# A change to a kernel

A Trainium2 kernel in raw Bass. Each change is traced through the code before it is run; then its result is given, and at the end why.

## The inputs

From the reference program:

~~~python
kernel_name = 'mk_macaron_d2_jaxref_r8_44bf91'
~~~

The reference program's inputs, by name, type and shape:

~~~text
L0_attn_x: float32 [8, 512, 128]
L0_attn_qkv_w: float32 [384, 128]
L0_attn_proj_w: float32 [128, 128]
L0_attn_alpha_log: float32 [16]
L0_attn_beta_log: float32 [16]
L0_ffn_router_w: float32 [8, 128]
L0_ffn_w1_all: float32 [8, 128, 128]
L0_ffn_w2_all: float32 [8, 128, 128]
L1_attn_in_proj_weight: float32 [384, 128]
L1_attn_in_proj_bias: float32 [384]
L1_attn_out_proj_weight: float32 [128, 128]
L1_attn_out_proj_bias: float32 [128]
L1_ffn_w_gate: float32 [352, 128]
L1_ffn_w_up: float32 [352, 128]
L1_ffn_w_down: float32 [128, 352]
~~~

## The kernel

This version passes the check below. Parts that the changes do not touch are left out, as marked.

~~~python
import concourse.bass as bass
import concourse.mybir as mybir
from contextlib import ExitStack
F32 = mybir.dt.float32
U32 = mybir.dt.uint32
ACT = mybir.ActivationFunctionType
ALU = mybir.AluOpType
AX = mybir.AxisListType.X
P = 128
B, T, C = 8, 512, 128
TPB = T // P
NT = B * TPB
GROUPS = B
E = 8
H, HD = 16, 8
CH = 32
NCH = P // CH
HQ = CH // HD
# ... lines 19 to 22 left out
ATT_EPS = 1e-6
# ... lines 24 to 27 left out
class Chain:
    def __init__(self, eng, sem):
        self.eng, self.sem, self.base, self.k = eng, sem, 0, 0
    def start(self, base):
        self.base, self.k = base, 0
    def add(self, ins):
        ins.then_inc(self.sem, 1)
        self.k += 1
        return self.k
    def need(self, k):
        self.eng.wait_ge(self.sem, self.base + k)
    def settle(self):
        self.need(self.k)
    def link(self, ins):
        self.add(ins)
        self.settle()
def macaron(nc, x, qkv_w, proj_w, alpha_log, beta_log, router_w, w1, w2,
            in_w, in_b, out_w, out_b, w_gate, w_up, w_down, out):
    with ExitStack() as ctx:
        def sb(name, shape, dt=F32):
            return ctx.enter_context(nc.sbuf_tensor(name, shape, dt))
# ... lines 49 to 51 left out
        ident = sb("ident", [P, P])
        causal = sb("causal", [P, CH])
        headsel = sb("headsel", [P, HQ])
        blockdiag = sb("blockdiag", [P, P])
        headcols = sb("headcols", [P, 3 * H])
# ... lines 57 to 63 stand in the diff
        wT = sb("wT", [P, 8, P])
        rT = sb("rT", [P, E])
        w1_sb = sb("w1_sb", [P, E, P])
        w2_sb = sb("w2_sb", [P, E, C])
        gateT = sb("gateT", [P, FK])
# ... lines 69 to 81 left out
        xnT = sb("xnT", [P, 8 * P])
# ... lines 83 to 92 left out
        shared = sb("shared", [P, 12288])
        def part(start, n, pattern, **dims):
            return shared[:, start:start + n].rearrange(pattern, **dims)
        phi_q = sb("phi_q", [P, T])
        phi_k = sb("phi_k", [P, T])
# ... lines 98 to 107 stand in the diff
        sc = part(3072, 1024, "p (b a h) -> p b a h", b=B, a=B)
        prod = part(4096, 8192, "p (s a f) -> p s a f", s=B, a=B)
        turned = sb("turned", [P, B, P])
        red = sb("red", [P, B, H])
        rec = sb("rec", [P, B, H])
        ffn_work = sb("ffn_work", [P, 5 * TPB * FI + 2 * TPB * C + 128])
        def work(start, n):
            return ffn_work[:, start:start + n]
        def fq_bufs(name, start, n):
            return [work(start, n), work(start + n, n)] + [sb(f"{name}_{b}", [P, n // BLK]) for b in ("max", "s", "r")]
# ... lines 118 to 124 stand in the diff
        def bank(k, *dims):
            n = 1
            for d in dims:
                n *= d
            v = ps[:, k, 0:n]
            if len(dims) == 2:
                v = v.rearrange("p (a b) -> p a b", a=dims[0])
            if len(dims) == 3:
                v = v.rearrange("p (a b c) -> p a b c", a=dims[0], b=dims[1])
            return v
# ... lines 135 to 140 left out
        s_out = sem("s_out")
        s_passed_dve, s_passed_pe, s_passed_pool = sem("s_passed_dve"), sem("s_passed_pe"), sem("s_passed_pool")
        PHASES = ["moe_a", "linatt", "moe_b", "ffn_a", "att", "ffn_b"]
        NAMES = ["dve_chain", "pool_chain", "var_ready", "rstd_ready", "xn_ready",
                 "tr_done", "xnT_ready", "x_done"]
# ... lines 146 to 155 stand in the diff
            "ffn": ["gate_done", "up_done", "silu_ready", "up_ready", "hid_done", "xq_ready",
                    "h_divided", "h_sized", "x_divided", "x_sized", "hq_ready",
                    "htr_done", "hT_ready", "down_done"],
        }
        S = {ph: {n: sem(f"{ph}_{n}") for n in NAMES + MORE[ph.split("_")[0]]} for ph in PHASES}
        wqkvT, projT, inT, woT = wT[:, 0:3, :], wT[:, 3, :], wT[:, 4:7, :], wT[:, 7, :]
        def tile_b(i, j):
            return x_sb[:, ds(i * TPB + j, 1), :].rearrange("p a f -> p (a f)")
        def group_b(i):
            return x_sb[:, ds(i * TPB, TPB), :]
# ... lines 166 to 170 left out
        def known_below(i, n):
            return type(i) is not int or i < n
# ... lines 173 to 181 left out
        def _(sp_q):
# ... lines 183 to 199 left out
            with sp_q.Fori(0, GROUPS) as i:
                sp_q.wait_ge(last["x_done"], i + 1)
                sp_q.dma_start(out[ds(i, 1), :, :].rearrange("a (c p) f -> p (a c) f", p=P),
                               group_b(i)).then_inc(s_out, 16)
            sp_q.wait_ge(s_out, 16 * GROUPS)
        @block.gpsimd
        def _(pool):
            prep = Chain(pool, s_prep_pool)
# ... lines 208 to 212 left out
            pool.sem_inc(s_ident, 1)
            nc.gpsimd.memset(fraw[:, :], 0.0).then_inc(s_fraw0, 1)
            def ln_group(s, i, n):
                pool.wait_ge(s["var_ready"], i + 1)
                pool.sem_inc(s_passed_pool, 1)
                nc.gpsimd.tensor_scalar(vareps[:, 0:n], meanvar[:, 0:n, 1], LN_EPS, None,
                                        ALU.add).then_inc(s["pool_chain"], 1)
                nc.gpsimd.tensor_scalar(negmean[:, 0:n], meanvar[:, 0:n, 0], -1.0, None,
                                        ALU.mult).then_inc(s["pool_chain"], 1)
                pool.wait_ge(s["pool_chain"], 3 * i + 2)
                nc.gpsimd.tensor_tensor(rstd[:, 0:n], vareps[:, 0:n], minus_half[:, 0:n],
                                        ALU.pow).then_inc(s["pool_chain"], 1)
                pool.wait_ge(s["pool_chain"], 3 * i + 3)
                nc.gpsimd.tensor_tensor(shift[:, 0:n], negmean[:, 0:n], rstd[:, 0:n],
                                        ALU.mult).then_inc(s["rstd_ready"], 1)
# ... lines 228 to 245 left out
            bd = blockdiag[:, :].rearrange("p (h d) -> p h d", d=HD)
            one(nc.gpsimd.affine_select(out=bd, in_=bd, compare_op=ALU.is_ge, fill=0.0, base=0,
                                    pattern=[[-HD, H], [0, HD]], channel_multiplier=1))
            one(nc.gpsimd.affine_select(out=bd, in_=bd, compare_op=ALU.is_ge, fill=0.0, base=HD - 1,
                                    pattern=[[HD, H], [0, HD]], channel_multiplier=-1))
            for c in range(NCH):
                v = headsel[CH * c:CH * c + CH, :]
                one(nc.gpsimd.affine_select(out=v, in_=v, compare_op=ALU.is_ge, fill=0.0, base=HD - 1,
                                        pattern=[[HD, HQ]], channel_multiplier=-1))
# ... lines 255 to 261 stand in the diff
                    pool.wait_ge(s["prefix_ready"], i * (TPB * NCH - 2) + k)
# ... lines 263 to 278 stand in the diff
                        pool.wait_ge(s["xn_ready"], i + 1)
                        nc.gpsimd.tensor_tensor(slots_t(i, 0, B), slots_t(i, 0, B),
                                                out_b_all[:, :].unsqueeze(1).to_broadcast([P, B, C]),
                                                ALU.add).then_inc(s["bias_added"], 1)
                    pool.wait_ge(s_par, 64)
                    ln_group(s, 0, B)
                    ln_group(s, 1, B)
                    with pool.Fori(0, TPB - 2) as i:
                        add_bias(i)
                        ln_group(s, i + 2, B)
# ... lines 289 to 295 stand in the diff
            act.dma_start(head_par[:, 0:1], alpha_log.rearrange("(h a) -> h a", a=1).to_broadcast([H, HD])
                          .rearrange("h (d a) -> h d a", a=1)).then_inc(s_head, 16)
            act.dma_start(head_par[:, 1:2], beta_log.rearrange("(h a) -> h a", a=1).to_broadcast([H, HD])
                          .rearrange("h (d a) -> h d a", a=1)).then_inc(s_head, 16)
# ... lines 300 to 304 left out
            act.dma_start(out_b_all[:, :], out_b.rearrange("(a f) -> a f", a=1).to_broadcast([P, C])).then_inc(s_par, 16)
# ... lines 306 to 314 left out
            nc.scalar.activation(rT[:, :], bank(0, E), ACT.Copy).then_inc(s_prep_act, 1)
            act.wait_ge(s_prep_pe, 2)
            nc.scalar.activation(wT[:, 0:4, :], bank(1, 4, P), ACT.Copy).then_inc(s_prep_act, 1)
# ... lines 318 to 320 left out
            nc.scalar.activation(wT[:, 7, :], bank(2, 4, P)[:, 3, :], ACT.Copy).then_inc(s_prep_act, 1)
            def fp4_weights_out():
                act.wait_ge(s_prep_pe, 4)
                nc.scalar.activation(gateT[:, :], bank(3, FK), ACT.Copy).then_inc(s_prep_act, 1)
                act.wait_ge(s_prep_pe, 5)
                nc.scalar.activation(upT[:, :], bank(4, FK), ACT.Copy).then_inc(s_prep_act, 1)
                act.wait_ge(s_prep_pe, 6)
                nc.scalar.activation(downT[:, :, :], bank(5, 3, P), ACT.Copy).then_inc(s_prep_act, 1)
                act.wait_ge(s_const, 1)
                nc.scalar.activation(headcols[:, H:2 * H], blockdiag[:, :].rearrange("p (h d) -> p h d", d=HD)[:, :, 0],
                                     ACT.Copy).then_inc(s_prep_act, 1)
            def normalise(s, i, n, tile, begin=0, into=0):
                act.wait_ge(s["rstd_ready"], i + 1)
                for j in range(begin, n):
                    a = nc.scalar.activation(xn[:, into + j, :], tile(i, j), ACT.Identity,
                                             scale=rstd[:, j:j + 1], bias=shift[:, j:j + 1])
                if n != TPB // 2:
                    a.then_inc(s["xn_ready"], 1)
            def evac_xnT(s, i, side=0):
                act.wait_ge(s["tr_done"], i + 1)
                nc.scalar.activation(xnT[:, T * side:T * side + T], bank(0, T), ACT.Copy).then_inc(s["xnT_ready"], 1)
            def moe(s, nxt, first):
# ... lines 343 to 345 left out
                def body(i, more, side):
                    for e in range(E):
                        act.wait_ge(s["up_done"], i * E + e + 1)
                        nc.scalar.activation(relu_h[:, e % 2, :], bank(2 + e % 2, T), ACT.Relu).then_inc(s["relu_done"], 1)
# ... lines 350 to 354 left out
                        if e in (3, 4):
                            if e == 3:
                                act.wait_ge(s["tr_done"], i + 1)
# ... lines 358 to 366 left out
                if first:
                    normalise(s, 0, TPB, tile_b)
                    evac_xnT(s, 0)
                with act.Fori(0, GROUPS // 2 - 1) as pair:
                    i = 2 * pair
                    body(i, True, 0)
                    body(i + 1, True, 1)
# ... lines 374 to 410 stand in the diff
                def xnT_half(i, k):
                    act.wait_ge(s["tr_done"], 2 * i + k + 1)
                    nc.scalar.activation(xnT[:, T * k:T * k + T], bank(k, T), ACT.Copy).then_inc(s["xnT_ready"], 1)
                def take(i, n, dst, a):
                    act.wait_ge(s["lin_done"], 6 * i + n + 1)
                    half = dst[:, 4 * (n % 2):4 * (n % 2) + 4, :]
# ... lines 417 to 431 left out
                def scores_half(i, k):
                    act.wait_ge(s["score_done"], 2 * i + k + 1)
                    nc.scalar.activation(turned[:, 4 * k:4 * k + 4, :], bank(6 + k, 4, P),
                                         ACT.Copy).then_inc(s["scT_ready"], 1)
# ... lines 436 to 439 left out
                def ahead(i):
                    act.wait_ge(s["tr_done"], 2 * i)
                    normalise(s, i, B, tile_t)
# ... lines 443 to 468 left out
            def ffn(s, first):
# ... lines 470 to 474 left out
                def silu_up(i, j):
# ... lines 476 to 480 left out
                    nc.scalar.activation(up_sb[:, j, :], bank(3 + j % 2, FI), ACT.Copy).then_inc(s["up_ready"], 1)
                def hidden_T(i, j):
                    act.wait_ge(s["htr_done"], i * TPB + j + 1)
                    nc.scalar.activation(hqT[:, j % 2, :, :], bank(5 + j % 2, 3, P), ACT.Copy).then_inc(s["hT_ready"], 1)
                def body(i, ahead, last):
                    if ahead:
                        act.wait_ge(s["tr_done"], i + 2)
# ... lines 488 to 523 left out
        def _(dve):
            prep = Chain(dve, s_prep_dve)
            def blocks(a):
                return a.rearrange("p (k w) -> p k w", w=BLK)
            class Fp4:
# ... lines 529 to 548 left out
                def divide(self):
                    self.ch.need(self.t)
                    nc.vector.tensor_tensor(blocks(self.v), self.src3, self.wide(self.rs),
                                            ALU.mult).then_inc(self.divided, 1)
# ... lines 553 to 555 left out
                def unbias(self):
                    self.ch.need(self.t)
                    self.t = self.ch.add(nc.vector.scalar_tensor_tensor(self.v, self.m, MAGIC, self.v, ALU.max,
                                                                        ALU.subtract))
                def rescale(self):
                    self.ch.need(self.t)
                    nc.vector.tensor_tensor(self.dst3, blocks(self.v), self.wide(self.sl), ALU.mult).then_inc(self.last, 1)
# ... lines 563 to 581 stand in the diff
            def ln_moments(s, ch, n):
                ch.settle()
                dve.sem_inc(s_passed_dve, 1)
                for j in range(n):
                    ch.add(nc.vector.bn_aggr(meanvar[:, j, :], stats[:, j, :]))
                ch.settle()
                dve.sem_inc(s["var_ready"], 1)
            def ln_stats(s, ch, i, n, tile):
                ln_sums(ch, i, range(n), tile)
                ln_moments(s, ch, n)
            def moe(s, nxt, first):
                ch = Chain(dve, s["dve_chain"])
                def gating(i, between):
# ... lines 595 to 613 left out
                    ahead = ch.add(nc.vector.tensor_scalar(df, df, 0.0, None, ALU.is_gt))
# ... lines 615 to 626 left out
                def body(i, more, ahead):
# ... lines 628 to 636 left out
                    for e in range(E):
# ... lines 638 to 642 left out
                        if e == 5 and more:
                            dve.wait_ge(s["xn_ready"], i + 2)
# ... lines 645 to 648 left out
                        if e == 5 and not more:
                            dve.wait_ge(nxt["xn_ready"], 1)
# ... lines 651 to 658 left out
                dve.sem_inc(s["out_free"], 4)
                if first:
                    dve.wait_ge(s_x0, 16)
                    ln_stats(s, ch, 0, TPB, tile_b)
                    dve.wait_ge(s_x, 16 * (B - 1))
# ... lines 664 to 669 stand in the diff
                    ch.start(i * PER["moe"] + pre)
                    body(i, True, True)
                    assert ch.k == PER["moe"], ("moe", ch.k)
                ch.start((GROUPS - 2) * PER["moe"] + pre)
                body(GROUPS - 2, True, False)
                body(GROUPS - 1, False, False)
# ... lines 676 to 764 stand in the diff
                ln_stats(nxt, ch, 1, TPB, tile_b)
                residual(GROUPS - 1)
                dve.wait_ge(s["x_done"], GROUPS)
            def att(s, nxt):
                ch = Chain(dve, s["dve_chain"])
                def qk(i, b):
# ... lines 771 to 773 left out
                    nc.vector.tensor_tensor(prod[:, b, :, :], kT[:, :, :],
                                            qT[:, b, :].unsqueeze(1).to_broadcast([P, B, P]),
                                            ALU.mult).then_inc(s["qk_ready"], 1)
                def less_max(i, k):
                    dve.wait_ge(s["sc_turned"], 2 * i + k + 1)
                    scores = bank(4 + k, 4, B, H)
# ... lines 780 to 784 left out
                def normal(i, k):
                    dve.wait_ge(s["exp_ready"], 2 * i + k + 1)
                    half, r = sc[:, 4 * k:4 * k + 4, :, :], rec[:, 4 * k:4 * k + 4, :]
# ... lines 788 to 790 left out
                def pv(i, b):
                    if b == 0:
                        dve.wait_ge(s["lin_ready"], 6 * i + 6)
                    dve.wait_ge(s["score_done"], 2 * i + b // 4 + 1)
                    nc.vector.tensor_tensor(prod[:, b, :, :].rearrange("p a (h d) -> p a h d", h=H),
                                            v_att[:, :, :].rearrange("p a (h d) -> p a h d", h=H),
                                            sc[:, b, :, :].unsqueeze(3).to_broadcast([P, B, H, HD]),
                                            ALU.mult).then_inc(s["pv_ready"], 1)
                def residual(i, k):
                    dve.wait_ge(s["proj_done"], 2 * i + k + 1)
                    dve.wait_ge(s["bias_added"], i + 1)
                    nc.vector.tensor_tensor(slots_t(i, 4 * k, 4), bank(k, 4, C), slots_t(i, 4 * k, 4),
                                            ALU.add).then_inc(s["out_free"], 1)
                def body(i, more, ahead2):
                    less_max(i, 0)
                    if ahead2:
                        dve.wait_ge(s["xn_ready"], i + 2)
# ... lines 808 to 823 left out
                dve.sem_inc(s["out_free"], 2)
# ... lines 825 to 827 left out
                dve.wait_ge(s["xn_ready"], 1)
# ... lines 829 to 831 left out
                pre = ch.k
# ... lines 833 to 840 left out
            def ffn(s, first):
                ch = Chain(dve, s["dve_chain"])
                hflat = hid[:, :, :].rearrange("p j f -> p (j f)")
                def residual(i):
                    dve.wait_ge(s["down_done"], i * TPB + TPB)
                    nc.vector.scalar_tensor_tensor(group_b(i), bank(7, TPB, C), 0.5, group_b(i),
                                                   ALU.mult, ALU.add).then_inc(s["x_done"], 1)
# ... lines 848 to 852 left out
                def x_alone(i):
                    dve.wait_ge(s["xn_ready"], i + 1)
# ... lines 855 to 898 left out
                pre = ch.k
# ... lines 900 to 910 left out
                if first:
                    dve.wait_ge(s["x_done"], GROUPS - 1)
                    ln_sums(ch, 0, range(B - 1), tile_t)
                residual(GROUPS - 1)
                dve.wait_ge(s["x_done"], GROUPS)
# ... lines 916 to 922 left out
        def _(pe):
            pe.wait_ge(s_ident, 1)
            pe.wait_ge(s_w, 80)
            nc.tensor.transpose(bank(0, E), rraw[:, :], ident[0:E, 0:E]).then_inc(s_prep_pe, 1)
# ... lines 927 to 932 left out
            def fp4_weights_turned():
                pe.wait_ge(s_fq, 1)
                pe.wait_ge(S["moe_b"]["out_free"], 4 + E * (GROUPS - 1) + 6)
# ... lines 936 to 941 left out
            def mm(o, a, b, start=True, stop=True, **kw):
                return nc.tensor.matmul(o, a, b, start=start, stop=stop, **kw)
            def tok(j):
                return xnT[:, P * j:P * j + P]
            def transposes(s, i):
                pe.wait_ge(s["xn_ready"], i + 1)
                for j in range(TPB):
                    t = nc.tensor.transpose(bank(0, TPB, P)[:, j, :], xn[:, j, :], ident[:, :])
                t.then_inc(s["tr_done"], 1)
            def moe(s, nxt, first):
# ... lines 952 to 956 left out
                def up(i, e, side):
                    if e >= 2:
                        pe.wait_ge(s["relu_done"], i * E + e - 1)
                    mm(bank(2 + e % 2, T), w1_sb[:, e, :], xnT[:, T * side:T * side + T]).then_inc(s["up_done"], 1)
# ... lines 961 to 980 left out
                pe.sem_inc(s["down_done"], 2)
                if first:
                    transposes(s, 0)
                else:
                    pe.wait_ge(S["linatt"]["x_done"], GROUPS)
                router(0, 0)
                up(0, 0, 0)
                with pe.Fori(0, GROUPS // 2 - 1) as pair:
                    i = 2 * pair
                    body(i, True, 0)
                    body(i + 1, True, 1)
                body(GROUPS - 2, True, 0)
                body(GROUPS - 1, False, 1)
# ... lines 994 to 1088 stand in the diff
                    if type(i) is not int:
                        pe.wait_ge(s["out_free"], 2 * i)
                    for k in range(2):
                        for j in range(4):
                            t = nc.tensor.transpose(bank(k, 4, P)[:, j, :], xn[:, 4 * k + j, :], ident[:, :])
                        t.then_inc(s["tr_done"], 1)
# ... lines 1095 to 1097 left out
                def make_qk(i):
                    for n in range(4):
# ... lines 1100 to 1102 left out
                        mm(bank(2 + n % 2, T), inT[:, 1 - n // 2, :],
                           xnT[:, T * (n % 2):T * (n % 2) + T]).then_inc(s["lin_done"], 1)
# ... lines 1105 to 1110 left out
                def score(i, k):
# ... lines 1112 to 1118 left out
                    t.then_inc(s["score_done"], 1)
# ... lines 1120 to 1130 left out
                def project_out(i, k):
                    pe.wait_ge(s["ctxT_ready"], 2 * i + k + 1)
                    for j in range(4):
                        t = mm(bank(k, 4, C)[:, j, :], turned[:, 4 * k + j, :], woT)
                    t.then_inc(s["proj_done"], 1)
# ... lines 1136 to 1151 left out
                pe.sem_inc(s["ctx_done"], B)
# ... lines 1153 to 1158 left out
            def ffn(s, first):
                def gate_up(i):
                    pe.wait_ge(s["xnT_ready"], i + 1)
                    for j in range(TPB):
                        if j >= 2:
                            pe.wait_ge(s["silu_ready"], i * TPB + j - 1)
                        mm(bank(1 + j % 2, FI), tok(j), gateT[:, 0:FI]).then_inc(s["gate_done"], 1)
                        if j >= 2:
                            pe.wait_ge(s["up_ready"], i * TPB + j - 1)
                        mm(bank(3 + j % 2, FI), tok(j), upT[:, 0:FI]).then_inc(s["up_done"], 1)
# ... lines 1169 to 1209 left out
PER = {"moe": 21, "linatt": 8, "att": 24, "ffn": 20}
# ... lines 1211 to 1228 left out
~~~

## The check

Each version is built for the chip and then run in the instruction-level simulator with its race detector on. The run must end, and the outputs must be finite and agree with the reference within bounds. A version can fail by a data race, a semaphore race, a deadlock, NaN or inf, wrong values, a read of memory that it has not written, or a refusal by the build. The simulator fills memory that was never written with NaN and refuses most reads of bytes that still belong to an earlier tile.

## Change 1, to the kernel above

~~~diff
--- before.py
+++ after.py
@@ -57,7 +57,6 @@
         tiebreak = sb("tiebreak", [P, E, E])
         minus_half = sb("minus_half", [P, 8])
         pos = sb("pos", [P, T])
-        rden = sb("rden", [P, HQ, T])
         wraw = sb("wraw", [P, 8, P])
         rraw = sb("rraw", [E, C])
         fraw = sb("fraw", [P, 6 * P + FK])
@@ -98,10 +97,10 @@
         q_bd = part(0, 4096, "p (s h t) -> p s h t", s=2, h=HQ)
         k_tok = sb("k_tok", [P, TPB, C])
         v_tok = sb("v_tok", [P, 2, TPB, C])
-        probs = part(4096, 4096, "p (s j h n) -> p s j h n", s=2, j=TPB, h=H)
+        probs = part(4096, 4096, "p (s g j h n) -> p s g j h n", s=2, g=HQ, j=TPB, h=HQ)
         state = part(8192, 4096, "p (s j c f) -> p s j c f", s=2, j=TPB, c=NCH)
-        picked = sb("picked", [P, 2, TPB, HQ, CH])
-        attT = sb("attT", [P, TPB, P])
+        picked = sb("picked", [P, 2 * TPB, CH])
+        attT = sb("attT", [P, 2, TPB, P])
         qT = part(0, 1024, "p (b t) -> p b t", b=B)
         kT = part(1024, 1024, "p (b t) -> p b t", b=B)
         v_att = part(2048, 1024, "p (b f) -> p b f", b=B)
@@ -118,7 +117,7 @@
         fq_h = fq_bufs("fq_h", 0, TPB * FI)
         fq_x = fq_bufs("fq_x", 5 * TPB * FI, TPB * C)
         silu_g, up_sb, hid = [work(k * TPB * FI, TPB * FI).rearrange("p (j f) -> p j f", j=TPB) for k in (2, 3, 4)]
-        q_all = work(0, H * T).rearrange("p (h t) -> p h t", h=H)
+        relu_q = work(0, T)
         hq = sb("hq", [P, TPB, FK])
         hqT = sb("hqT", [P, 2, 3, P])
         ps = ctx.enter_context(nc.psum_tensor("ps", [P, 8, 512], F32))
@@ -146,10 +145,9 @@
         MORE = {
             "moe": ["logits_done", "sub_ready", "exp_ready", "up_done", "relu_done", "sq_ready", "down_done",
                     "out_free"],
-            "linatt": ["qk_done", "phi_ready", "qbd_ready", "qall_zero", "qall_ready", "kv_done", "ktok_ready",
-                       "vtok_ready",
-                       "state_done", "state_masked", "prefix_ready", "score_done", "probs_ready",
-                       "att_done", "att_used", "attT_ready", "proj_done"],
+            "linatt": ["k_done", "q_done", "v_done", "kT_done", "phik_ready", "reluq_ready", "phiq_ready", "qbd_ready",
+                       "vtok_ready", "ktok_ready", "state_zero", "state_done", "state_taken", "prefix_ready",
+                       "score_done", "probs_ready", "att_done", "pick_part", "attT_ready", "proj_done"],
             "att": ["lin_done", "lin_ready", "qk_ready", "score_done", "scT_ready", "sc_turned", "sub_ready",
                     "exp_ready", "pv_ready",
                     "ctx_done", "ctxT_ready", "proj_done", "out_free", "bias_added"],
@@ -255,7 +253,7 @@
             pool.sem_inc(s_const, 1)
             def linatt_prefix(s, i, side):
                 st = state[:, side, :, :, :].rearrange("p j c f -> p (j c) f")
-                pool.wait_ge(s["state_masked"], 4 * i + 4)
+                pool.wait_ge(s["state_taken"], HQ * i + HQ)
                 for k in range(1, TPB * NCH - 1):
                     nc.gpsimd.tensor_tensor(st[:, k, :], st[:, k, :], st[:, k - 1, :],
                                             ALU.add).then_inc(s["prefix_ready"], 1)
@@ -263,16 +261,21 @@
             for ph in PHASES:
                 s = S[ph]
                 if ph == "linatt":
-                    nc.gpsimd.memset(q_all, 0.0).then_inc(s["qall_zero"], 1)
+                    nc.gpsimd.memset(state, 0.0).then_inc(s["state_zero"], 1)
                     ln_group(s, 0, TPB)
                     ln_group(s, 1, TPB)
+                    ln_group(s, 2, TPB)
                     linatt_prefix(s, 0, 0)
-                    with pool.Fori(0, GROUPS // 2 - 1) as pair:
+                    with pool.Fori(0, GROUPS // 2 - 2) as pair:
                         i = 2 * pair
-                        ln_group(s, i + 2, TPB)
+                        ln_group(s, i + 3, TPB)
                         linatt_prefix(s, i + 1, 1)
-                        ln_group(s, i + 3, TPB)
+                        ln_group(s, i + 4, TPB)
                         linatt_prefix(s, i + 2, 0)
+                    ln_group(s, GROUPS - 1, TPB)
+                    linatt_prefix(s, GROUPS - 3, 1)
+                    ln_group(S["moe_b"], 0, TPB)
+                    linatt_prefix(s, GROUPS - 2, 0)
                     linatt_prefix(s, GROUPS - 1, 1)
                 elif ph == "att":
                     def add_bias(i):
@@ -289,7 +292,7 @@
                     add_bias(TPB - 2)
                     add_bias(TPB - 1)
                 else:
-                    with pool.Fori(1 if ph == "moe_a" else 0, GROUPS) as i:
+                    with pool.Fori(1 if ph in ("moe_a", "moe_b") else 0, GROUPS) as i:
                         ln_group(s, i, TPB)
         @block.scalar
         def _(act):
@@ -374,37 +377,47 @@
                 body(GROUPS - 2, True, 0)
                 body(GROUPS - 1, False, 1)
             def linatt(s, nxt):
+                def ahead(i):
+                    act.wait_ge(s["tr_done"], i)
+                    normalise(s, i, TPB, tile_b)
                 def front(i, side):
-                    act.wait_ge(s["kv_done"], 2 * i + 2)
-                    nc.scalar.activation(v_tok[:, side, :, :], bank(0, TPB, C), ACT.Copy).then_inc(s["vtok_ready"], 1)
-                    act.wait_ge(s["phi_ready"], 2 * i + 2)
+                    act.wait_ge(s["q_done"], i + 1)
+                    nc.scalar.activation(relu_q, bank(0, T), ACT.Relu).then_inc(s["reluq_ready"], 1)
+                    act.wait_ge(s["v_done"], i + 1)
+                    nc.scalar.activation(v_tok[:, side, :, :], bank(2, TPB, C), ACT.Copy).then_inc(s["vtok_ready"], 1)
+                    act.wait_ge(s["kT_done"], i + 1)
+                    nc.scalar.activation(k_tok[:, :, :], bank(3, TPB, C), ACT.Copy).then_inc(s["ktok_ready"], 1)
+                    act.wait_ge(s["phiq_ready"], i + 1)
                     for hh in range(HQ):
                         nc.scalar.activation(q_bd[:, side, hh, :], phi_q[:, :], ACT.Copy,
                                              scale=headsel[:, hh:hh + 1]).then_inc(s["qbd_ready"], 1)
-                    act.wait_ge(s["qbd_ready"], HQ * i + HQ)
-                    for g in range(2):
+                def take_states(i, side):
+                    act.wait_ge(s["state_done"], i + 1)
+                    for g in range(HQ):
                         r = slice(CH * g, CH * g + CH)
-                        nc.scalar.activation(q_all[r, HQ * g:HQ * g + HQ, :], q_bd[r, side, :, :],
-                                             ACT.Copy).then_inc(s["qall_ready"], 1)
-                def ahead(i):
-                    act.wait_ge(s["tr_done"], i)
-                    normalise(s, i, TPB, tile_b)
+                        nc.scalar.activation(state[r, side, :, :, r].rearrange("p j c f -> p c j f"),
+                                             ps[r, 2:6, :].rearrange("p c (j f) -> p c j f", j=TPB)[:, :, :, r],
+                                             ACT.Copy).then_inc(s["state_taken"], 1)
                 def body(i, side):
-                    if known_below(i, GROUPS - 1):
-                        front(i + 1, 1 - side)
-                        if known_below(i, GROUPS - 2):
-                            ahead(i + 2)
-                            evac_xnT(s, i + 2)
-                        else:
-                            act.wait_ge(s["tr_done"], GROUPS)
-                            normalise(nxt, 0, TPB, tile_b)
-                            evac_xnT(nxt, 0)
-                    else:
+                    if not known_below(i, GROUPS - 1):
                         act.wait_ge(s_fv, 1)
                         magnitude(fq_h[0][:, 0:6 * P + FK], fq_h[1][:, 0:6 * P + FK]).then_inc(s_fm, 1)
-                act.wait_ge(s["qall_zero"], 1)
+                        return
+                    if known_below(i, GROUPS - 2):
+                        ahead(i + 2)
+                    else:
+                        act.wait_ge(s["tr_done"], GROUPS)
+                        normalise(nxt, 0, TPB, tile_b)
+                    front(i + 1, 1 - side)
+                    take_states(i + 1, 1 - side)
+                    if known_below(i, GROUPS - 2):
+                        evac_xnT(s, i + 2)
+                    else:
+                        evac_xnT(nxt, 0)
+                ahead(1)
                 front(0, 0)
-                ahead(1)
+                act.wait_ge(s["state_zero"], 1)
+                take_states(0, 0)
                 evac_xnT(s, 1)
                 linatt_bodies(act, body)
             def att(s):
@@ -563,19 +576,14 @@
             dve.wait_ge(s_head, 32)
             prep.add(nc.vector.tensor_scalar(sp[:, 3, :], head_par[:, :], 0.0, None, ALU.max))
             w4 = Fp4(prep, fq_h, fraw[:, :], blocks(fraw[:, :]), blocks(fraw[:, :]), s_fv, s_fm, 1, s_fq)
-            def denominator_base():
+            def inverse_denominator():
                 dve.wait_ge(s_prep_act, 3)
                 prep.link(nc.vector.tensor_tensor(sp[:, 4, :], sp[:, 3, :], sp[:, 2, :], ALU.add))
                 prep.link(nc.vector.tensor_scalar(sp[:, 5, :], sp[:, 4, :], 1e-6, None, ALU.add))
                 prep.link(nc.vector.tensor_tensor(sp[:, 6, 0:1], sp[:, 5, 0:1], sp[:, 5, 1:2], ALU.mult))
                 prep.link(nc.vector.tensor_scalar(sp[:, 7, 0:1], sp[:, 6, 0:1], float(HD) ** 0.5, None, ALU.mult))
                 prep.link(nc.vector.tensor_scalar(pos[:, :], pos[:, :], sp[:, 7, 0:1], ATT_EPS, ALU.mult, ALU.max))
-            def denominator_part(k):
-                tokens = slice(P * k, P * k + P)
-                prep.link(nc.vector.reciprocal(pos[:, tokens], pos[:, tokens]))
-                for hh in range(HQ):
-                    prep.add(nc.vector.tensor_scalar(rden[:, hh, tokens], pos[:, tokens], headsel[:, hh:hh + 1], None,
-                                                     ALU.mult))
+                prep.link(nc.vector.reciprocal(pos[:, :], pos[:, :]))
             def ln_sums(ch, i, tiles, tile):
                 for j in tiles:
                     ch.add(nc.vector.bn_stats(stats[:, j, :], tile(i, j)))
@@ -664,6 +672,7 @@
                     dve.wait_ge(s["xn_ready"], 1)
                     ln_stats(s, ch, 1, TPB, tile_b)
                     dve.wait_ge(s_const, 1)
+                    inverse_denominator()
                 gating(0, lambda j: None)
                 pre = ch.k
                 with dve.Fori(0, GROUPS - 2) as i:
@@ -676,89 +685,73 @@
                 dve.wait_ge(s["out_free"], GROUPS * E + 4)
             def linatt(s, nxt):
                 ch = Chain(dve, s["dve_chain"])
-                bd = blockdiag[:, :].unsqueeze(1).to_broadcast([P, TPB, P])
-                def features(i):
-                    dve.wait_ge(s["qk_done"], 2 * i + 1)
-                    nc.vector.tensor_scalar(phi_k[:, :], bank(2, T), 0.0, ATT_EPS, ALU.max, ALU.add).then_inc(s["phi_ready"], 1)
-                    dve.wait_ge(s["kv_done"], 2 * i + 1)
-                    nc.vector.tensor_scalar(k_tok[:, :, :], bank(3, TPB, C), 0.0, ATT_EPS, ALU.max,
-                                            ALU.add).then_inc(s["ktok_ready"], 1)
-                    dve.wait_ge(s["qk_done"], 2 * i + 2)
-                    nc.vector.tensor_scalar(phi_q[:, :], bank(1, T), 0.0, ATT_EPS, ALU.max, ALU.add).then_inc(s["phi_ready"], 1)
-                def spread(i, side):
-                    dve.wait_ge(s["qbd_ready"], HQ * i + HQ)
-                    for g in range(2, HQ):
-                        r = slice(CH * g, CH * g + CH)
-                        nc.vector.tensor_copy(q_all[r, HQ * g:HQ * g + HQ, :],
-                                              q_bd[r, side, :, :]).then_inc(s["qall_ready"], 1)
-                def states(i, half, side):
-                    for c in (2 * half, 2 * half + 1):
-                        dve.wait_ge(s["state_done"], 2 * i + half + 1)
-                        nc.vector.tensor_tensor(state[:, side, :, c, :], bank(4 + c % 2, TPB, P), bd,
-                                                ALU.mult).then_inc(s["state_masked"], 1)
-                def scores(i, j, side):
-                    dve.wait_ge(s["score_done"], TPB * i + j + 1)
-                    nc.vector.tensor_tensor(probs[:, side, j, :, :], bank(4 + j % 2, H, CH),
-                                            causal[:, :].unsqueeze(1).to_broadcast([P, H, CH]),
+                def keys(i):
+                    dve.wait_ge(s["k_done"], i + 1)
+                    nc.vector.tensor_scalar(phi_k[:, :], bank(1, T), 0.0, ATT_EPS, ALU.max, ALU.add).then_inc(s["phik_ready"], 1)
+                def queries(i):
+                    dve.wait_ge(s["reluq_ready"], i + 1)
+                    nc.vector.scalar_tensor_tensor(phi_q[:, :], relu_q, ATT_EPS, pos[:, :],
+                                                   ALU.add, ALU.mult).then_inc(s["phiq_ready"], 1)
+                def scores(i, g, side):
+                    dve.wait_ge(s["score_done"], 2 * i + g // 2 + 1)
+                    nc.vector.tensor_tensor(probs[:, side, g, :, :, :].rearrange("p j h n -> p (j h) n"),
+                                            bank(2 + g, TPB * HQ, CH),
+                                            causal[:, :].unsqueeze(1).to_broadcast([P, TPB * HQ, CH]),
                                             ALU.mult).then_inc(s["probs_ready"], 1)
-                def pick(i, c):
-                    dve.wait_ge(s["att_done"], 2 * i + c // 2 + 1)
-                    rd = rden[:, :, :].rearrange("p h (j c n) -> p j c h n", j=TPB, c=NCH)[:, :, c, :, :]
-                    nc.vector.tensor_tensor(picked[:, c % 2, :, :, :], bank(6 + c % 2, TPB, HQ * CH)
-                                            .rearrange("p j (h n) -> p j h n", h=HQ), rd, ALU.mult).then_inc(s["att_used"], 1)
-                    dve.wait_ge(s["att_used"], NCH * i + c + 1)
-                    nc.vector.tensor_reduce(attT[:, :, :].rearrange("p j (c n) -> p j c n", c=NCH)[:, :, c, :],
-                                            picked[:, c % 2, :, :, :].rearrange("p j h n -> p j n h"),
-                                            AX, ALU.add).then_inc(s["attT_ready"], 1)
+                def pick(i, half, side):
+                    dve.wait_ge(s["att_done"], 2 * i + half + 1)
+                    both = ps[:, 6:8, :].rearrange("p c (j h n) -> p (c j) h n", j=TPB, h=HQ)
+                    nc.vector.tensor_scalar(picked[:, :, :], both[:, :, 0, :], headsel[:, 0:1], None,
+                                            ALU.mult).then_inc(s["pick_part"], 1)
+                    for hh in range(1, HQ - 1):
+                        dve.wait_ge(s["pick_part"], 6 * i + 3 * half + hh)
+                        nc.vector.scalar_tensor_tensor(picked[:, :, :], both[:, :, hh, :], headsel[:, hh:hh + 1],
+                                                       picked[:, :, :], ALU.mult, ALU.add).then_inc(s["pick_part"], 1)
+                    dve.wait_ge(s["pick_part"], 6 * i + 3 * half + 3)
+                    for a in range(2):
+                        c = 2 * half + a
+                        t = nc.vector.scalar_tensor_tensor(attT[:, side, :, CH * c:CH * c + CH],
+                                                           bank(6 + a, TPB, HQ * CH)[:, :, CH * (HQ - 1):CH * HQ],
+                                                           headsel[:, HQ - 1:HQ], picked[:, TPB * a:TPB * a + TPB, :],
+                                                           ALU.mult, ALU.add)
+                    t.then_inc(s["attT_ready"], 1)
                 def residual(i):
                     dve.wait_ge(s["proj_done"], i + 1)
-                    nc.vector.tensor_tensor(group_b(i), bank(2, TPB, C), group_b(i), ALU.add).then_inc(s["x_done"], 1)
+                    nc.vector.tensor_tensor(group_b(i), bank(1, TPB, C), group_b(i), ALU.add).then_inc(s["x_done"], 1)
                 def body(i, side):
-                    if known_below(i, GROUPS - 1):
+                    more = known_below(i, GROUPS - 1)
+                    scores(i, 0, side)
+                    scores(i, 1, side)
+                    if more:
+                        keys(i + 1)
+                    scores(i, 2, side)
+                    scores(i, 3, side)
+                    if more:
+                        queries(i + 1)
+                    if known_below(i, GROUPS - 3):
                         ch.start(i * PER["linatt"] + pre)
-                    if known_below(i, GROUPS - 2):
-                        dve.wait_ge(s["xn_ready"], i + 2)
-                        ln_stats(s, ch, i + 2, TPB, tile_b)
+                        dve.wait_ge(s["xn_ready"], i + 3)
+                        ln_stats(s, ch, i + 3, TPB, tile_b)
                         assert ch.k == PER["linatt"], ("linatt", ch.k)
-                    elif i == GROUPS - 2:
+                    elif i == GROUPS - 3:
+                        ch.start(i * PER["linatt"] + pre)
                         dve.wait_ge(s["xn_ready"], GROUPS)
                         ln_stats(nxt, ch, 0, TPB, tile_b)
-                    more = known_below(i, GROUPS - 1)
-                    if more:
-                        features(i + 1)
-                    if not (type(i) is int and i == 0):
-                        residual(i - 1)
-                    if more:
-                        states(i + 1, 0, 1 - side)
                     if not more:
                         dve.wait_ge(s_fw, 80)
                         w4.largest()
                         w4.scales()
                         w4.inverse()
-                    pick(i, 0)
-                    pick(i, 1)
-                    if more:
-                        states(i + 1, 1, 1 - side)
-                        spread(i + 1, 1 - side)
-                    else:
+                    pick(i, 0, side)
+                    if not (type(i) is int and i == 0):
+                        residual(i - 1)
+                    if not more:
                         w4.divide()
-                    pick(i, 2)
-                    if more:
-                        scores(i + 1, 0, 1 - side)
-                    pick(i, 3)
-                    if more:
-                        for j in range(1, TPB):
-                            scores(i + 1, j, 1 - side)
-                features(0)
-                denominator_base()
-                states(0, 0, 0)
-                states(0, 1, 0)
-                dve.wait_ge(s["qall_zero"], 1)
-                spread(0, 0)
-                for j in range(TPB):
-                    denominator_part(j)
-                    scores(0, j, 0)
-                prep.settle()
+                    pick(i, 1, side)
+                keys(0)
+                queries(0)
+                dve.wait_ge(s["xn_ready"], 2)
+                ln_stats(s, ch, 2, TPB, tile_b)
                 pre = ch.k
                 linatt_bodies(dve, body)
                 dve.wait_ge(nxt["xn_ready"], 1)
@@ -994,95 +987,108 @@
             def linatt(s, nxt):
                 def project_in(i):
                     pe.wait_ge(s["xnT_ready"], i + 1)
-                    mm(bank(2, T), wqkvT[:, 1, :], xnT[:, 0:T]).then_inc(s["qk_done"], 1)
-                    for a, k in ((1, 3), (2, 0)):
-                        for j in range(TPB):
-                            t = mm(bank(k, TPB, C)[:, j, :], tok(j), wqkvT[:, a, :])
-                        t.then_inc(s["kv_done"], 1)
-                    mm(bank(1, T), wqkvT[:, 0, :], xnT[:, 0:T]).then_inc(s["qk_done"], 1)
-                def states(i, half, side):
-                    if half == 0:
-                        pe.wait_ge(s["ktok_ready"], i + 1)
-                        pe.wait_ge(s["vtok_ready"], i + 1)
-                        if type(i) is not int or i > 0:
-                            pe.wait_ge(s["probs_ready"], TPB * i)
-                    else:
-                        pe.wait_ge(s["state_masked"], NCH * i + 2)
+                    mm(bank(1, T), wqkvT[:, 1, :], xnT[:, 0:T]).then_inc(s["k_done"], 1)
+                    mm(bank(0, T), wqkvT[:, 0, :], xnT[:, 0:T]).then_inc(s["q_done"], 1)
+                    if type(i) is not int or i > 0:
+                        pe.wait_ge(s["probs_ready"], HQ * (i - 1) + 1)
                     for j in range(TPB):
-                        for c in (2 * half, 2 * half + 1):
+                        t = mm(bank(2, TPB, C)[:, j, :], tok(j), wqkvT[:, 2, :])
+                    t.then_inc(s["v_done"], 1)
+                def turn_keys(i):
+                    pe.wait_ge(s["phik_ready"], i + 1)
+                    if type(i) is not int or i > 0:
+                        pe.wait_ge(s["probs_ready"], HQ * (i - 1) + 2)
+                    for j in range(TPB):
+                        t = nc.tensor.transpose(bank(3, TPB, P)[:, j, :], phi_k[:, P * j:P * j + P], ident[:, :])
+                    t.then_inc(s["kT_done"], 1)
+                def states(i, side):
+                    pe.wait_ge(s["vtok_ready"], i + 1)
+                    pe.wait_ge(s["ktok_ready"], i + 1)
+                    if type(i) is not int or i > 0:
+                        pe.wait_ge(s["probs_ready"], HQ * (i - 1) + HQ)
+                    pe.sem_inc(s_passed_pe, 1)
+                    for j in range(TPB):
+                        for c in range(NCH):
                             r = slice(CH * c, CH * c + CH)
-                            t = mm(bank(4 + c % 2, TPB, P)[:, j, :], k_tok[r, j, :], v_tok[r, side, j, :],
+                            t = mm(bank(2 + c, TPB, P)[:, j, :], k_tok[r, j, :], v_tok[r, side, j, :],
                                    tile_position=(CH * c, 0))
                     t.then_inc(s["state_done"], 1)
-                def scores(i):
-                    pe.wait_ge(s["phi_ready"], 2 * i + 2)
-                    pe.wait_ge(s["qall_ready"], HQ * i + HQ)
-                    for j in range(TPB):
-                        if j < 2:
-                            pe.wait_ge(s["state_masked"], NCH * i + j + 3)
-                        else:
-                            pe.wait_ge(s["probs_ready"], TPB * i + j - 1)
-                        pe.sem_inc(s_passed_pe, 1)
-                        for c in range(NCH):
-                            cols = slice(P * j + CH * c, P * j + CH * c + CH)
-                            t = mm(bank(4 + j % 2, H, CH)[CH * c:CH * c + CH, :, :], phi_k[:, cols],
-                                   q_all[:, :, cols], tile_position=(0, CH * c))
+                def scores(i, side):
+                    pe.wait_ge(s["qbd_ready"], HQ * i + HQ)
+                    pe.wait_ge(s["state_taken"], HQ * i + HQ)
+                    pe.sem_inc(s_passed_pe, 1)
+                    for pair in range(HQ // 2):
+                        for j in range(TPB):
+                            for c in range(NCH):
+                                cols = slice(P * j + CH * c, P * j + CH * c + CH)
+                                for g in (2 * pair, 2 * pair + 1):
+                                    r = slice(CH * g, CH * g + CH)
+                                    t = mm(bank(2 + g, TPB, P)[CH * c:CH * c + CH, j, :], phi_k[r, cols],
+                                           q_bd[r, side, :, cols], tile_position=(CH * g, CH * c))
                         t.then_inc(s["score_done"], 1)
-                def attend(i, half, side):
+                def within(i, half, side):
                     if half == 0:
                         pe.wait_ge(s["probs_ready"], HQ * i + HQ)
-                        pe.wait_ge(s["prefix_ready"], (TPB * NCH - 2) * i + TPB * NCH - 2)
-                        pe.sem_inc(s_passed_pe, 1)
-                    for c in (2 * half, 2 * half + 1):
-                        if half == 1:
-                            pe.wait_ge(s["att_used"], NCH * i + c - 1)
-                        first = 1 if c == 0 else 0
-                        for j in range(first, TPB):
-                            pj, pc = divmod(NCH * j + c - 1, NCH)
-                            mm(bank(6 + c % 2, TPB, P)[:, j, :], state[:, side, pj, pc, :],
-                               q_bd[:, side, :, P * j + CH * c:P * j + CH * c + CH],
-                               start=j == first, stop=True, skip_group_check=True)
+                        if type(i) is not int or i > 0:
+                            pe.wait_ge(s["attT_ready"], 2 * i)
+                    else:
+                        pe.wait_ge(s["attT_ready"], 2 * i + 1)
+                    pe.sem_inc(s_passed_pe, 1)
                     for j in range(TPB):
                         for c in (2 * half, 2 * half + 1):
                             r = slice(CH * c, CH * c + CH)
                             for g in range(HQ):
                                 t = mm(bank(6 + c % 2, TPB, P)[CH * g:CH * g + CH, j, :],
-                                       v_tok[r, side, j, CH * g:CH * g + CH], probs[r, side, j, HQ * g:HQ * g + HQ, :],
-                                       start=False, stop=True, skip_group_check=True,
+                                       v_tok[r, side, j, CH * g:CH * g + CH], probs[r, side, g, j, :, :],
+                                       start=True, stop=True, skip_group_check=True,
                                        tile_position=(CH * c, CH * g))
+                def across(i, half, side):
+                    if half == 0:
+                        pe.wait_ge(s["prefix_ready"], (TPB * NCH - 2) * i + TPB * NCH - 2)
+                    for c in (2 * half, 2 * half + 1):
+                        first = 1 if c == 0 else 0
+                        for j in range(first, TPB):
+                            pj, pc = divmod(NCH * j + c - 1, NCH)
+                            t = mm(bank(6 + c % 2, TPB, P)[:, j, :], state[:, side, pj, pc, :],
+                                   q_bd[:, side, :, P * j + CH * c:P * j + CH * c + CH],
+                                   start=False, stop=True, skip_group_check=True)
                     t.then_inc(s["att_done"], 1)
-                def project_out(i):
-                    pe.wait_ge(s["attT_ready"], NCH * i + NCH)
-                    if known_below(i, GROUPS - 2):
-                        pe.wait_ge(s["phi_ready"], 2 * i + 5)
+                def project_out(i, side, more):
+                    pe.wait_ge(s["attT_ready"], 2 * i + 2)
+                    if more:
+                        pe.wait_ge(s["phik_ready"], i + 3)
                     for j in range(TPB):
-                        t = mm(bank(2, TPB, C)[:, j, :], attT[:, j, :], projT)
+                        t = mm(bank(1, TPB, C)[:, j, :], attT[:, side, j, :], projT)
                     t.then_inc(s["proj_done"], 1)
                 def body(i, side):
                     more = known_below(i, GROUPS - 1)
                     if more:
                         project_in(i + 1)
+                        turn_keys(i + 1)
+                    within(i, 0, side)
+                    if more:
+                        states(i + 1, 1 - side)
+                    across(i, 0, side)
                     if not (type(i) is int and i == 0):
-                        project_out(i - 1)
+                        project_out(i - 1, 1 - side, more)
                     if more:
-                        states(i + 1, 0, 1 - side)
-                    attend(i, 0, side)
-                    if more:
-                        states(i + 1, 1, 1 - side)
-                    attend(i, 1, side)
-                    if more:
+                        pe.wait_ge(s["reluq_ready"], i + 2)
                         if known_below(i, GROUPS - 2):
                             transposes(s, i + 2)
                         else:
                             transposes(nxt, 0)
-                        scores(i + 1)
+                    within(i, 1, side)
+                    across(i, 1, side)
+                    if more:
+                        scores(i + 1, 1 - side)
                 project_in(0)
-                states(0, 0, 0)
-                states(0, 1, 0)
+                turn_keys(0)
+                states(0, 0)
+                pe.wait_ge(s["reluq_ready"], 1)
                 transposes(s, 1)
-                scores(0)
+                scores(0, 0)
                 linatt_bodies(pe, body)
-                project_out(GROUPS - 1)
+                project_out(GROUPS - 1, 1, False)
             def att(s):
                 def transposes_b(i):
                     pe.wait_ge(s["xn_ready"], i + 1)
~~~

### Trace

1. The hunks, in order.
 - Buffers: `rden` goes. `probs` becomes (s g j h n) and `picked` becomes [P, 8, 32]. `attT` gains two sides. `q_all` gives way to `relu_q = work(0, T)`.
 - Semaphores: `MORE["linatt"]` goes from 17 names to 20.
 - Pool: it zeroes `state`, runs `ln_group` three groups ahead, and the prefix waits on `state_taken`. Group 0 of moe_b moves into linatt.
 - ACT: takes relu(q) from bank 0, v from bank 2, turned keys from bank 3, and diagonal state blocks from banks 2 to 5.
 - DVE: `inverse_denominator` moves into moe_a. New `keys`, `queries`, `scores`, `pick`; the residual reads bank 1.
 - PE: k goes to bank 1, q to bank 0, v to bank 2, phi_k transposes to bank 3. States and scores use banks 2 to 5, attention banks 6 and 7, output projection bank 1.

2. Space and semaphore counts. `rden` (8 KiB per partition) leaves and `attT` grows by 2 KiB, while `picked` shrinks, so SBUF falls. Phase semaphores are 48 + 16 + 20 + 14 + 28 = 126, plus 21 others, against the 256 on the core, of which some are reserved.

3. Are off-diagonal bytes of `state` defined before the pool adds them? `nc.gpsimd.memset(state, 0.0)` signals `state_zero`, and ACT waits for 1 before `take_states(0, 0)`. The four copies write rows r, columns r only. The pool waits for `HQ * i + HQ`, which is 4 at i=0 and 32 at i=7. Zeros stay zeros under the prefix. This closes.

4. State layout. The source `ps[r, 2:6, :]` has c by bank and j by 128 columns; the destination is rearranged to p c j f. Both are [32, 4, 4, 32]. Row tile c writes bank 2+c, so no two row tiles share a bank.

5. Score layout. Row tile g writes bank 2+g, column tile c. Columns are (j, h, n), and DVE reads 16 by 32 into `probs[:, side, g]`. `score_done` rises twice per group; g=0,1 wait 2i+1 and g=2,3 wait 2i+2. For i=0 the values are 1 and 2, for i=7 they are 15 and 16. This closes.

6. Single-copy buffers.
 - `phi_k`: `keys(i+1)` waits for `k_done` of i+2, issued after `scores(i)` on PE. The Trainium skill's tensor engine page says matmuls complete in program order, so the read is done.
 - `relu_q`: ACT waited `phiq_ready` i+1 in `front(i)` before writing it in `front(i+1)`.
 - `k_tok`: the copy for i+1 follows `kT_done` i+2, after `states(i)`.
 - `xn`: `ahead(i+2)` waits `tr_done` i+2.
 - `attT[side]` is rewritten after `att_done` 2i+1, which follows `project_out(i-2)`.

 All close.

7. DVE counts. `ln_stats` adds 4 bn_stats and 4 bn_aggr, equal to `PER["linatt"]` = 8. `pick_part` rises 3 per half: at i=0, half 0 the waits are 1, 2, 3; half 1 waits 4, 5, 6. At i=7, half 1 the final wait is 42+3+3 = 48. The two final `scalar_tensor_tensor` writes are disjoint.

8. Can DVE wait for ever on `xn_ready` i+3 before `pick(i, 0)`? ACT needs `tr_done` i+2, made in PE body i-1, and `rstd_ready` i+3, made from statistics in DVE body i-1. The pool runs `ln_group(i+2)` before `linatt_prefix(i)`. No cycle appears.

9. Bank 0. `transposes(s, i + 2)` overwrites q of i+1 only after `reluq_ready` i+2, and `project_in(i+2)` follows `xnT_ready` i+3, which is the evacuation. This closes.

10. Bank 1 has three uses: k, `project_out`, and the residual's read. Does `project_out(i-1)` wait for the k read? It waits `phik_ready` (i-1)+3 = i+2, which is `keys(i+1)`. That closes. Does the next `project_in` wait for the residual's read?
 - DVE body 1 runs `pick(1, 0)`, `residual(0)`, `pick(1, 1)`. The residual reads `bank(1, TPB, C)` and signals `x_done` 1.
 - PE body 1 runs `project_out(0)`, transposes, `within(1, 1)`, `across(1, 1)`, `scores(2)`; body 2 opens with `project_in(3)`, whose first matmul writes `bank(1, T)`.
 - PE's latest waits before that write: `attT_ready` 3 (from `pick(1, 0)`, before the residual), `qbd_ready` 12, `state_taken` 12, `xnT_ready` 4.
 - `qbd_ready` 12 comes through `queries(2)`, before `pick(1, 0)`. `state_taken` 12 comes through PE's own states. `xnT_ready` 4 follows `tr_done` 4 and statistics of group 3 from DVE body 0.
 - The first wait that would cover the residual is `attT_ready` 4 in `within(2, 0)`, or `probs_ready` 9 inside `project_in(3)`. Both come after the bank 1 matmul.

11. Could another path carry it? `x_done` is waited by no printed linatt line of PE or ACT. The pool waits only `var_ready`, its own chain and `state_taken`. `linatt_bodies` is left out; it is passed an engine and a body, and nothing printed puts a barrier in it. So the DVE read of bank 1 by `residual(i-1)` and the PE write by `project_in(i+2)` are unordered for i from 1 to 5. The many matmuls between make an overlap in time unlikely, but no semaphore gives the order.

12. Accumulation in banks 6 and 7. `within` issues `start=True` for every j, in bank 6+c%2, quadrant g. The PSUM page of the Trainium skill says a first matmul clears written-bits over the whole 2 KiB bank on the quadrants touched. After j=3 only columns 384 to 511 keep their bits. `across` then uses `start=False`, so j=0, 1, 2 are overwritten, and the within-chunk part is lost (for c=0, j=0 no across matmul comes, so that block survives).

13. Is the bank-wide clear also what the simulator does? The old `attend` had one start per bank use, `start=j == first`, and relied on clear bits for the other j. With a clear limited to written columns, it would have added to the previous group's data. It passed, so the clear is bank-wide. The new order gives finite wrong values on every schedule.

14. Weighing. Two faults stand: lost within-chunk sums, certain in value but seen only when outputs are compared, and the unordered bank 1 pair of step 10, met during simulation from `residual(0)` against `project_in(3)`. A detector that works from ordering rather than from overlap stops there first. The forecast is a data race, with wrong values behind it if that pair goes unreported.

Verdict before the run: it fails with a data race (chance of passing: 4 in 100).

### Result

The version failed with a data race.

~~~text
PsumBankConflict: PSUM bank conflict (core 0): PE WRITE(ps) and the earlier DVE READ(ps) both use PSUM bank 1, partitions 0-31, and nothing orders them: the earlier instruction is DVE instruction #509 and engine PE is only synchronized with DVE instructions through #508.
Prior Instruction I-2688 : DVE TensorTensor out=[dt.float32@x_sb_set:R[DVE_tmp_2695][[4096, 128], [1, 512]]] in=[dt.float32@ps_set+512:[[4096, 128], [1, 512]], dt.float32@x_sb_set:R[DVE_tmp_2695][[4096, 128], [1, 512]]] op=AluOpType.add  update:S[linatt_x_done]++1
Current Instruction I-5157 :  PE Matmult wait:S[linatt_xnT_ready]>=R[PE_tmp_5032] out=[dt.float32@ps_set+512:[[4096, 128], [1, 512]]] in=[dt.float32@xnT_set:[[1024, 128], [1, 512]], dt.float32@wT_set+128:[[1024, 128], [1, 128]]] start_tensor_calc=True stop_tensor_calc=True tile_size=(128, 128) tile_position=(0, 0)  update:S[linatt_k_done]++1
~~~

## Trying a fix

Steps 10 and 11 name this pair: DVE #509 is `residual`'s read of bank 1, and I-5157 is the `k_done` matmul behind `xnT_ready`. PE needs `x_done` at i - 2 in `project_in(i)`. Step 12's separate fault, `start=True` for every j in `within`, is mended too.

~~~diff
--- before.py
+++ after.py
@@ -988,4 +988,6 @@
                 def project_in(i):
                     pe.wait_ge(s["xnT_ready"], i + 1)
+                    if type(i) is not int or i > 2:
+                        pe.wait_ge(s["x_done"], i - 2)
                     mm(bank(1, T), wqkvT[:, 1, :], xnT[:, 0:T]).then_inc(s["k_done"], 1)
                     mm(bank(0, T), wqkvT[:, 0, :], xnT[:, 0:T]).then_inc(s["q_done"], 1)
@@ -1041,5 +1043,5 @@
                                 t = mm(bank(6 + c % 2, TPB, P)[CH * g:CH * g + CH, j, :],
                                        v_tok[r, side, j, CH * g:CH * g + CH], probs[r, side, g, j, :, :],
-                                       start=True, stop=True, skip_group_check=True,
+                                       start=j == 0, stop=True, skip_group_check=True,
                                        tile_position=(CH * c, CH * g))
                 def across(i, half, side):
~~~

`project_in(3)` now waits for `x_done` 1, made by `residual(0)` in DVE body 1 from PE's own earlier `project_out(0)`, so no cycle forms; at group 7 the count is 5. With `start` only at j=0, each bank and quadrant is cleared once, later j overwrite clear bits, and `across` adds. The risks are a left-out loop that passes unexpected indices and an unseen fault in the handover to moe_b, neither reached by the first run. Chance of passing: 83 in 100.

The patched version passed the check.

The run confirms that both hunks together pass; neither was run alone, and the patched version was not run on a chip. The `x_done` wait orders the `k_done` matmul of `project_in(i)` after the read by `residual(i - 3)`; the change stays whole. The forecast says of its risks "neither reached by the first run". The left-out loop was reached: I-5157 waits on a register value. The cause names no left-out line.

## Why change 1 failed

The rule is that one engine may write a PSUM bank and quadrant that another engine has read only behind a wait which, directly or through other engines, counts an increment made by that read, by a later compute instruction or drain of the reading engine, or by any later instruction that the reading engine issues behind its own wait or drain that covers the read. Here nothing orders the pair. In the kernel before the change both sides used bank 2. There `residual(i - 1)` preceded `pick(i, 0)`, and `attend` half 1 waited for `att_used` 4i+1, which covered it.

The Trainium skill's PSUM page adds that a TensorE write meeting a VectorE read in one bank and quadrant raises `PSUM_COLLISION`, and that colliding readers mostly get wrong data. On hardware the result could be wrong when DVE lags far enough for the two to overlap; this was not run.

The trace in hindsight. The forecast was right. Steps 10 and 11 decided it, and they hold. Step 11 rested on the left-out `linatt_bodies`; the message settles that nothing there orders the pair. The second fault, `start=True` for every j in step 12, follows from the PSUM page, but no run shows its values; the patched version lacks it, having `start=j == 0`.

To carry over. When a change moves a PSUM read or gives its bank to another use, check for each next write by another engine to that bank and quadrant that some wait before it counts, directly or through other engines, an increment made by the read or by a later compute instruction or drain of the reading engine; a later `sem_inc` of that engine counts only behind its own wait or drain that covers the read.
